# A change to a kernel

A Trainium2 kernel in raw Bass for eight cores. Each change is traced through the code before it is run; then its result is given, and at the end why.

## The inputs

From the reference program:

~~~python
kernel_name = 'mk_decoder_postln_d2_seqx_r8_d0ede3'
~~~

The reference program's inputs, by name, type and shape, before any split over the cores:

~~~text
x: float32 [16, 64, 512]
ctx_4096: float32 [16, 64, 512]
L0_attn_weight_qkv: float32 [6144, 512]
L0_attn_weight_proj: float32 [512, 4096]
L0_xattn_Wq: float32 [512, 512]
L0_xattn_bq: float32 [512]
L0_xattn_Wk: float32 [512, 512]
L0_xattn_bk: float32 [512]
L0_xattn_Wv: float32 [512, 512]
L0_xattn_bv: float32 [512]
L0_xattn_interference: float32 [16, 4, 4]
L0_xattn_amp: float32 [1]
L0_xattn_Wo: float32 [512, 512]
L0_xattn_bo: float32 [512]
L0_ffn_W_base: float32 [512, 512]
L0_ffn_b_base: float32 [512]
L0_ffn_W_router: float32 [8, 512]
L0_ffn_b_router: float32 [8]
L0_ffn_lora_A: float32 [8, 512, 16]
L0_ffn_lora_B: float32 [8, 16, 512]
L1_attn_Wq: float32 [4096, 512]
L1_attn_Wk: float32 [1024, 512]
L1_attn_Wv: float32 [1024, 512]
L1_attn_Wo: float32 [512, 4096]
L1_xattn_Wq: float32 [512, 512]
L1_xattn_bq: float32 [512]
L1_xattn_Wk: float32 [512, 128]
L1_xattn_bk: float32 [128]
L1_xattn_Wv: float32 [512, 128]
L1_xattn_bv: float32 [128]
L1_xattn_Wo: float32 [512, 512]
L1_xattn_bo: float32 [512]
L1_ffn_router_w: float32 [512, 16]
L1_ffn_router_b: float32 [16]
L1_ffn_router_bias: float32 [16]
L1_ffn_ew1: float32 [16, 512, 128]
L1_ffn_eb1: float32 [16, 128]
L1_ffn_ew2: float32 [16, 512, 128]
L1_ffn_eb2: float32 [16, 128]
L1_ffn_ew3: float32 [16, 128, 512]
L1_ffn_eb3: float32 [16, 512]
L1_ffn_sw1: float32 [512, 256]
L1_ffn_sb1: float32 [256]
L1_ffn_sw2: float32 [512, 256]
L1_ffn_sb2: float32 [256]
L1_ffn_sw3: float32 [256, 512]
L1_ffn_sb3: float32 [512]
~~~

## The kernel

This version passes the check below. Parts that the changes do not touch are left out, as marked.

~~~python
from contextlib import ExitStack
import numpy as np
import concourse.bass as bass
from concourse import mybir
F32 = mybir.dt.float32
F32R = mybir.dt.float32r
ALU = mybir.AluOpType
ACT = mybir.ActivationFunctionType
AX = mybir.AxisListType
CORES = 8
P = 128
SEQ_A, SEQ_B, DM = 16, 64, 512
# ... lines 13 to 16 left out
SB = SEQ_B
# ... lines 18 to 41 left out
class WeightStream:
# ... lines 43 to 72 left out
    def high(self, act, n):
# ... lines 74 to 77 left out
        self.nc.scalar.copy(self.w_hi[:, m % SPLIT_SLOTS, 0:w], self.raw[:, n % RAW_SLOTS, 0:w]).then_inc(self.hi_done, 1)
# ... lines 79 to 93 left out
class Core:
    def __init__(self, nc, ctx, d):
        self.nc, self.d = nc, d
        sb = lambda name, shape, dt=F32: ctx.enter_context(nc.sbuf_tensor(name, shape, dt))
# ... lines 98 to 102 left out
        self.bank = ctx.enter_context(nc.psum_tensor("banks", [P, 8, 512], F32))
        self.sem = lambda name: nc.alloc_semaphore(name=name)
        self.norm_semaphores = [self.sem("norm_" + name) for name in Norm.NAMES]
        self.cross_semaphores = [self.sem("cross_" + name) for name in CrossAttention.NAMES]
# ... lines 107 to 129 left out
class Norm:
    CHAIN = 6
    NAMES = ("step", "dev_done", "normed", "turned", "x_front_done", "x_back_done")
    def __init__(self, core, ctx, name, i, out_bank, turn_banks, out_done):
        self.core, self.nc, self.i = core, core.nc, i
        sb = lambda n, shape: ctx.enter_context(core.nc.sbuf_tensor(f"{name}_{n}", shape, F32))
# ... lines 136 to 139 left out
        self.out_done = out_done
        self.rows_done, self.rows_turned = [(a, KC * (i + 1)) for a in (self.normed, self.turned)]
    def rows(self, dve):
        nc, x = self.nc, self.core.x
        dve.wait_ge(*self.out_done)
# ... lines 145 to 162 left out
    def root(self, act, after=None):
# ... lines 164 to 172 left out
    def front(self, act):
        for k in range(KC - 1):
            act.wait_ge(self.turned, KC * self.i + k + 1)
            self.nc.scalar.copy(self.core.xT[:, k, :], self.turn_banks[k]).then_inc(self.x_front_done, 1)
# ... lines 177 to 187 left out
    def __init__(self, core, ctx, name, widths, rows={}):
# ... lines 189 to 201 left out
class ColumnAttention:
    def __init__(self, core, ctx):
        self.core, self.nc = core, core.nc
        sb = lambda name, shape, dt=F32, where=ctx: where.enter_context(core.nc.sbuf_tensor(f"l0a_{name}", shape, dt))
# ... lines 206 to 217 left out
        names = ("xq_loaded", "mask_loaded", "keys_loaded", "x_loaded", "q_done", "qT_hi_done", "qT_lo_done", "absorbed",
                 "qk_even_done", "qk_odd_done", "scores_done", "masked", "scores_turned", "top_done", "shifted", "exp_done",
                 "total_done", "inv_done", "prob_ready", "prob_turned", "probT_done",
                 "u_front_done", "u_back_done", "o_done", "o_hi_done", "o_lo_done", "out_done")
        (self.xq_loaded, self.mask_loaded, self.keys_loaded, self.x_loaded, self.q_done, self.qT_hi_done, self.qT_lo_done, self.absorbed,
         self.qk_even_done, self.qk_odd_done, self.scores_done, self.masked, self.scores_turned, self.top_done, self.shifted, self.exp_done,
         self.total_done, self.inv_done, self.prob_ready, self.prob_turned, self.probT_done,
         self.u_front_done, self.u_back_done, self.o_done, self.o_hi_done, self.o_lo_done, self.out_done) = map(sem, names)
# ... lines 226 to 235 left out
        for g in range(GROUPS):
            if g % 2 == 0:
                self.wv.append(block(BLOCK, (self.o_done, g + 2)))
            if g > 0:
                self.wo[g - 1] = [block(BLOCK, (self.out_done, 2 * g - 1 + h), split=True) for h in range(2)]
        self.wo[GROUPS - 1] = [block(BLOCK, (self.out_done, 2 * GROUPS - 1 + h), split=True) for h in range(2)]
        self.last = (self.out_done, 2 * GROUPS)
    def sync(self, sp):
        core, d = self.core, self.core.d
# ... lines 245 to 256 left out
    def tensor(self, pe):
        core, bank, stream = self.core, self.core.bank, self.core.stream
# ... lines 259 to 297 left out
        def turn_probs(q):
            pe.wait_ge(self.prob_ready, q + 1)
# ... lines 300 to 321 left out
        def values(g):
# ... lines 323 to 333 left out
            mm.then_inc(self.o_done, 1)
        def output(g):
            pe.wait_ge(self.o_lo_done, g + 1)
            for h in range(QPG):
# ... lines 338 to 342 left out
                if h % 2 == 1:
                    mm.then_inc(self.out_done, 1)
# ... lines 345 to 393 left out
    def scalar(self, act):
        nc, bank, stream = self.nc, self.core.bank, self.core.stream
        act.dma_start(self.core.xT[:].rearrange("p k n -> p (k n)"), self.core.d["xqT"]).then_inc(self.xq_loaded, 16)
        def read_absorbed(g):
            for c in (1, 3):
                act.wait_ge(self.absorbed, KC * g + c + 1)
                nc.scalar.copy(*self.absorbed_keys(g, c)).then_inc(self.qk_odd_done, 1)
        for g in range(GROUPS):
            act.wait_ge(self.q_done, g + 1)
            wait(act, self.absorbed, KC * (g - 1))
            nc.scalar.copy(self.qT_hi[:, g % 2], bank[:, g % 2, :]).then_inc(self.qT_hi_done, 1)
# ... lines 405 to 412 left out
        def read_probs(q):
            act.wait_ge(self.prob_turned, q + 1)
            nc.scalar.copy(*self.turned_probs(q)).then_inc(self.probT_done, 1)
        def read_averages(j):
            for i in (0, 1):
                act.wait_ge(self.averaged[i], j + 1)
                nc.scalar.copy(*self.averages(j, i)).then_inc(self.u_front_done, 1)
# ... lines 420 to 423 left out
                read_probs(q - 1)
        read_averages(0)
        read_probs(2)
        read_probs(3)
        for j in range(1, JS):
            read_averages(j)
        for n in self.wo[0]:
            stream.high(act, n)
        for g in range(GROUPS):
            act.wait_ge(self.o_done, g + 1)
            wait(act, self.out_done, 2 * (g - 1))
            nc.scalar.copy(*self.by_row(self.oT_hi, g)).then_inc(self.o_hi_done, 1)
            for n in self.next_outputs(g):
                stream.high(act, n)
    def vector_queries(self, dve):
        nc, bank, stream = self.nc, self.core.bank, self.core.stream
        nc.vector.memset(self.core.still[:], 0.0).then_inc(self.core.still_set, 1)
        def read_absorbed(g):
            for c in (0, 2):
                dve.wait_ge(self.absorbed, KC * g + c + 1)
                nc.vector.tensor_copy(*self.absorbed_keys(g, c)).then_inc(self.qk_even_done, 1)
        for g in range(GROUPS):
            dve.wait_ge(self.qT_hi_done, g + 1)
            nc.vector.tensor_tensor(self.qT_lo[:, g % 2], bank[:, g % 2, :], self.qT_hi[:, g % 2].bitcast(F32),
                                    ALU.subtract).then_inc(self.qT_lo_done, 1)
            if g % 2 == 0:
                stream.low(dve, self.wk[g // 2])
            if g > 0:
                read_absorbed(g - 1)
        read_absorbed(GROUPS - 1)
    def vector_softmax(self, dve):
        nc, bank = self.nc, self.core.bank
        def mask_scores(q):
            dve.wait_ge(self.scores_done, q + 1)
            wait(dve, self.scores_turned, q - 1)
            nc.vector.tensor_tensor(self.sT[:, q % 2], bank[:, q % 2, 0:2 * P].rearrange("p (j n) -> p j n", j=2),
                                    bcast(self.mask[:], 1, 2), ALU.add).then_inc(self.masked, 1)
        def shift(q):
            scores = bank[:, 2 + q % 2, 0:2 * P].rearrange("p (a b) -> p a b", b=PAIR_KEYS)
            dve.wait_ge(self.scores_turned, q + 1)
            nc.vector.tensor_reduce(self.top[:, q], scores, AX.X, ALU.max).then_inc(self.top_done, 1)
            dve.wait_ge(self.top_done, q + 1)
            nc.vector.tensor_tensor(self.prob[:, q], scores, bcast(self.top[:, q], 2, PAIR_KEYS), ALU.subtract).then_inc(self.shifted, 1)
        def row_totals(q):
            dve.wait_ge(self.exp_done, q + 1)
            nc.vector.tensor_reduce(self.total[:, q], self.prob[:, q], AX.X, ALU.add).then_inc(self.total_done, 1)
            dve.wait_ge(self.total_done, q + 1)
            nc.vector.reciprocal(self.inv[:, q], self.total[:, q]).then_inc(self.inv_done, 1)
        def read_averages(j):
            for i in (2, 3):
                dve.wait_ge(self.averaged[i], j + 1)
                nc.vector.tensor_copy(*self.averages(j, i)).then_inc(self.u_back_done, 1)
        dve.wait_ge(self.mask_loaded, 16)
        mask_scores(0)
        shift(0)
        for q in range(1, QUARTERS):
            mask_scores(q)
            row_totals(q - 1)
            shift(q)
        read_averages(0)
        row_totals(QUARTERS - 1)
        for j in range(1, JS):
            read_averages(j)
    def vector_values(self, dve):
        nc, stream = self.nc, self.core.stream
        for n in self.wo[0]:
            stream.low(dve, n)
        for g in range(GROUPS):
            dve.wait_ge(self.o_hi_done, g + 1)
            to, src = self.by_row(self.oT_lo, g)
            nc.vector.tensor_tensor(to, src, self.by_row(self.oT_hi, g)[0].bitcast(F32), ALU.subtract).then_inc(self.o_lo_done, 1)
            for n in self.next_outputs(g):
                stream.low(dve, n)
    def gpsimd(self, pool):
        nc = self.nc
        nc.gpsimd.memset(self.core.eps[:], EPS).then_inc(self.core.eps_set, 1)
        for q in range(QUARTERS):
            pool.wait_ge(self.inv_done, q + 1)
            nc.gpsimd.tensor_tensor(self.prob[:, q], self.prob[:, q], bcast(self.inv[:, q], 2, PAIR_KEYS), ALU.mult).then_inc(self.prob_ready, 1)
class CrossAttention:
# ... lines 504 to 510 stand in the diff
        self.places = 0 if mixed else 4
        self.W, self.U, self.D = DM // self.unit_rows // 2, P // self.unit_rows, 8 if mixed else 16
        if mixed:
            self.D = 1
# ... lines 515 to 521 stand in the diff
        self.Vmask = sb("Vmask", [P, 2, 2 * DM + 5 * self.D])
        self.prob = sb("prob", [P, 4, 8, SB])
        self.probT = sb("probT", [P, 3, 4, P])
        self.top, self.total, self.inv = [sb(n, [P, 4, 8]) for n in ("top", "total", "inv")]
        self.oT = sb("oT", [P, KC, P])
        self.row_mask, self.bo = small["row_mask"], small["bo"]
        self.biases = small["biases"][:].rearrange("p (i c) -> p i c", i=3)
        if mixed:
            self.inter, self.amp, self.same = small["inter"][:].rearrange("p (c j) -> p c j", c=KC), small["amp"], small["same"]
        else:
            self.v_bias = small["v_bias"]
# ... lines 533 to 539 stand in the diff
        if mixed:
            self.wq = [block(BLOCK, (self.q_done, 1)) for _ in range(2)]
            self.wv = [block(BLOCK, (self.v_done, 1)) for _ in range(2)]
        else:
            self.wv = [block(KC * P, (self.v_done, 2))]
            self.wq = [block(BLOCK, (self.q_done, 2)) for _ in range(2)]
        self.wo = [block(BLOCK, (self.out_done, self.once)) for _ in range(2)]
        self.last = (self.out_done, self.once)
    def unit(self, w, i):
        c, u = divmod(2 * w + i, self.U)
        return slice(u * self.unit_rows, (u + 1) * self.unit_rows), c
    def step(self, s):
        return (s, (0, 1)) if s < self.W - 1 else (self.W - 1, (s - self.W + 1,))
    def heads(self, a, s):
        w, units = self.step(s)
        return a[:, w % 4, 4 * units[0]:4 * units[-1] + 4]
    def turned(self, s):
        return self.core.bank[:, 4 if s < self.W else 0, :]
    def completes(self, w):
        return w * 2 // self.U if w >= 0 and (w + 1) * 2 % self.U == 0 else None
    def read_scores(self, w):
        return self.core.bank[:, 2 * (w % 2):2 * (w % 2) + 2, 0:4 * SB].rearrange("p i (u k) -> p i u k", u=4)
    def attended(self, c):
        return self.core.bank[:, 6 - c % 2, 0:P]
    def project_turned(self, pe, b, blocks, source, chunks=range(KC), features=range(KC), norm=None, first=None):
        banks = [b] * KC if isinstance(b, int) else b
        for k in chunks:
            if norm is not None:
                norm.ready(pe, k)
            if k % 2 == 0:
                self.core.stream.ready(pe, blocks[k // 2])
            for f in features:
                col = k % 2 * DM + f * P
                mm = pe.matmul(self.core.bank[:, banks[f], f * P:(f + 1) * P], self.core.stream.columns(blocks[k // 2], col, col + P),
                               source[:, k, :], start=k == 0 and (f == 0 or banks[f] != banks[f - 1]), stop=k == KC - 1, skip_group_check=True)
                if k == KC - 1 and f == first:
                    mm.then_inc(self.q_begun, 1)
        return mm
    def project_keys(self, pe):
        core = self.core
        pe.wait_ge(core.ctx_loaded, 16)
        self.project_turned(pe, 0, self.wk, core.ctx_raw).then_inc(self.k_done, 1)
    def project_values(self, pe, chunks=range(KC), features=range(KC)):
        core, bank = self.core, self.core.bank
        if self.mixed:
            mm = self.project_turned(pe, 6, self.wv, core.ctx_raw, chunks, features)
        else:
            mm = core.project(pe, bank[:, 1, 0:self.NV], self.wv, self.NV, source=core.ctx_raw, chunks=chunks)
        if chunks[-1] == KC - 1:
            mm.then_inc(self.v_done, 1)
    def mix_keys(self, pe):
        bank = self.core.bank
        pe.wait_ge(self.mix_step, 1 + 2 * KC)
        pe.wait_ge(self.kT_done, self.once)
        for c in range(KC):
            mm = pe.matmul(bank[:, 0, c * P:(c + 1) * P], self.mix[:, c, :], self.KT[:, c, :], start=True, stop=True, skip_group_check=True)
        mm.then_inc(self.k_mixed, 1)
    def mix_values(self, pe):
        bank = self.core.bank
        pe.wait_ge(self.vT_done, self.once)
        for c in range(KC):
            mm = pe.matmul(bank[:, 6, c * P:(c + 1) * P], self.VT[:, c, :], self.mix[:, c, :], start=True, stop=True, skip_group_check=True)
        mm.then_inc(self.v_mixed, 1)
    def tensor(self, pe, norm):
        core, bank = self.core, self.core.bank
        queries = self.Qmix if self.mixed else self.QT
        def scores(w):
            wait(pe, self.shifted, self.steps_past + w - 1)
            if self.mixed and w in (0, 4):
                pe.wait_ge(self.q_back_ready if w else self.q_front_ready, 1)
            if not self.mixed and w < 3:
                pe.wait_ge(self.qT_done, w + 3)
            for i in range(2):
                r, c = self.unit(w, i)
                for b in range(2):
                    mm = pe.matmul(bank[b * SB:(b + 1) * SB, 2 * (w % 2) + i, 0:4 * SB],
                                   queries[r, c, b * SB:(b + 1) * SB], self.Kmask[r, c, :, b * SB:(b + 1) * SB],
                                   start=True, stop=True, skip_group_check=True, tile_position=(r.start, b * SB))
            mm.then_inc(self.scores_done, 1)
        def turn_probs(s):
            w, units = self.step(s)
            if s < self.W:
                pe.wait_ge(self.prob_ready, self.past + s + 1)
# ... lines 623 to 629 left out
        def attend(s):
            w, units = self.step(s)
            pe.wait_ge(self.probT_ready, self.steps_past + s + 1)
            if s == 0:
                pe.wait_ge(self.v_masked, 2 * self.once)
            for b in range(2):
                for pair in range(2):
                    for i in units:
                        r, c = self.unit(w, i)
                        wait(pe, self.o_done, (self.once - 1) * KC + c - 1)
                        col = pair * DM + c * P
                        mm = pe.matmul(self.attended(c)[r, b * SB:(b + 1) * SB], self.Vmask[:, b, col + r.start:col + r.stop],
                                       self.probT[:, w % 3, 2 * i + pair, b * SB:(b + 1) * SB],
                                       start=pair == 0, stop=pair == 1, skip_group_check=True, tile_position=(0, r.start))
            mm.then_inc(self.av_done, 1)
        def output(c):
            if c is None:
                return
            pe.wait_ge(self.o_done, (self.once - 1) * KC + c + 1)
            mm = core.project(pe, bank[:, 7, :], self.wo, DM, start=False, source=self.oT, chunks=(c,))
            if c == KC - 1:
                mm.then_inc(self.out_done, 1)
        self.project_turned(pe, self.q_banks, self.wq, core.xT, (0, 1), norm=norm)
        if self.mixed:
            self.mix_keys(pe)
        self.project_turned(pe, self.q_banks, self.wq, core.xT, (2, 3), norm=norm, first=1 if self.mixed else 0).then_inc(self.q_done, 1)
        if self.mixed:
            self.project_values(pe, (0,), (0, 1))
            for h in range(2):
                pe.wait_ge(self.qT_done, h + 1)
                for c in (2 * h, 2 * h + 1):
                    mm = pe.matmul(bank[:, 4 + h, c % 2 * P:(c % 2 + 1) * P], self.mix[:, c, :], self.QT[:, c, :],
                                   start=True, stop=True, skip_group_check=True)
                mm.then_inc(self.q_mixed, 1)
            self.project_values(pe, (0,), (2, 3))
        else:
            core.busy(pe, 7, 2)
        pe.wait_ge(self.k_ready, self.once)
        scores(0)
        scores(1)
        if self.mixed:
            self.project_values(pe, (1, 2))
            scores(2)
            self.project_values(pe, (3,))
            scores(3)
            turn_probs(0)
            self.mix_values(pe)
            pe.wait_ge(self.x_biased, 1)
            core.residual(pe, bank[:, 7, :], True)
            scores(4)
            turn_probs(1)
            core.busy(pe, 5, 1)
            scores(5)
            core.busy(pe, 5, 1)
            turn_probs(2)
            core.busy(pe, 5, 2)
            attend(0)
            attend(1)
        else:
            pe.wait_ge(self.x_biased, 2)
            core.residual(pe, bank[:, 7, :], True)
            scores(2)
            core.busy(pe, 5, 5)
            scores(3)
            turn_probs(0)
            core.busy(pe, 5, 2)
        last = self.W - 1
        for w in range(3 if self.mixed else 1, last):
            if w + 3 < self.W:
                scores(w + 3)
            attend(w - 1)
            turn_probs(w)
            output(0 if self.mixed and w == 3 else self.completes(w - 1))
        turn_probs(last)
        turn_probs(last + 1)
        attend(last - 1)
        attend(last)
        attend(last + 1)
        output(self.completes(last - 1))
        output(KC - 1)
    def scalar_keys(self, act):
        nc, bank, stream = self.nc, self.core.bank, self.core.stream
        act.wait_ge(*self.small.loaded)
        if self.mixed:
            act.wait_ge(self.k_mixed, self.once)
            keys = bank[:, 0, :].rearrange("p (c n) -> p c n", c=KC)
        else:
            act.wait_ge(self.kT_done, self.once)
            keys = self.KT[:]
        for m in range(4):
            ins = nc.scalar.activation(self.Kmask[:, :, m, :], keys, ACT.Copy, scale=self.row_mask[:, m:m + 1])
# ... lines 721 to 727 stand in the diff
    def masked_v(self, b, m2):
        D, width = self.D, DM + 2 * self.D
# ... lines 730 to 736 stand in the diff
            src = v.rearrange("p (k d) -> p k d", d=D).unsqueeze(1).broadcast_to([SB, 2, P // D, D])
        return to[:, :, :, 0:D], src
    def scalar(self, act):
        nc, core, bank = self.nc, self.core, self.core.bank
        if self.mixed:
            self.scalar_keys(act)
            act.wait_ge(self.q_mixed, 2)
            nc.scalar.copy(self.Qmix[:, 2:4, :].rearrange("p c n -> p (c n)"), bank[:, 5, 0:2 * P]).then_inc(self.q_back_ready, 1)
        def read_probT(s):
            w, units = self.step(s)
            turned = slice(2 * units[0], 2 * units[-1] + 2)
            act.wait_ge(self.prob_turned, self.steps_past + s + 1)
            wait(act, self.av_done, self.steps_past + w - 2)
            nc.scalar.copy(self.probT[:, w % 3, turned], self.turned(s).rearrange("p (i n) -> p i n", i=4)[:, turned]).then_inc(self.probT_ready, 1)
        def exponent(s):
            act.wait_ge(self.shifted, self.steps_past + s + 1)
            nc.scalar.activation(self.heads(self.prob, s), self.heads(self.prob, s), ACT.Exp, scale=self.scale).then_inc(self.exp_done, 1)
        def read_attended(s):
            c = self.completes(self.step(s)[0])
            if s >= 0 and c is not None:
                act.wait_ge(self.av_done, self.steps_past + s + 1)
                nc.scalar.copy(self.oT[:, c, :], self.attended(c)).then_inc(self.o_done, 1)
        last = self.W - 1
        exponent(0)
        exponent(1)
        if self.mixed:
            act.wait_ge(self.v_done, 1)
            for c in range(KC):
                ins = nc.scalar.activation(self.VT[:, c, :], bank[:, 6, c * P:(c + 1) * P], ACT.Identity, bias=self.biases[:, 1, c:c + 1])
            ins.then_inc(self.vT_done, 1)
        for w in range(last):
            sooner = self.mixed and w in (1, 2)
            if not (self.mixed and w == 2):
                read_attended(w - 1)
            if sooner:
                exponent(w + 2)
            read_probT(w)
            if self.mixed and w == 2:
                read_attended(1)
            if w + 2 <= last and not sooner:
# ... lines 777 to 784 stand in the diff
        read_attended(last + 1)
    def vector_context(self, dve):
        nc, bank = self.nc, self.core.bank
        dve.wait_ge(*self.small.loaded)
        dve.wait_ge(self.k_done, self.once)
        self.add_bias(self.KT, 0, 0, range(KC)).then_inc(self.kT_done, 1)
        if not self.mixed:
            dve.wait_ge(self.v_done, self.once)
            nc.vector.tensor_tensor(self.v_rows[:], bank[:, 1, 0:P], self.v_bias[:], ALU.add).then_inc(self.v_read, 1)
    def build_mix(self, dve):
        nc, core = self.nc, self.core
        dve.wait_ge(*self.small.loaded)
        if self.mixed:
            nc.vector.tensor_scalar(self.inter, self.inter, self.amp[:, 0:1], 0.1, ALU.mult, ALU.mult).then_inc(self.mix_step, 1)
            dve.wait_ge(self.mix_step, 1)
            for c in range(KC):
                nc.vector.tensor_tensor(self.mix[:, c, :].rearrange("p (h j) -> p h j", j=4), bcast(self.same[:], 2, 4),
                                        bcast(self.inter[:, c], 1, 32), ALU.mult).then_inc(self.mix_step, 1)
                dve.wait_ge(self.mix_step, 2 + 2 * c)
                nc.vector.tensor_tensor(self.mix[:, c, :], self.mix[:, c, :], core.ident[:], ALU.add).then_inc(self.mix_step, 1)
    def add_bias(self, to, b, i, chunks):
        chunks = slice(chunks[0], chunks[-1] + 1)
        return self.nc.vector.tensor_tensor(to[:, chunks], self.core.bank[:, b, :].rearrange("p (c n) -> p c n", c=KC)[:, chunks],
                                            bcast(self.biases[:, i, chunks], 2, P), ALU.add)
    def vector(self, dve):
        nc, core, bank = self.nc, self.core, self.core.bank
        dve.wait_ge(self.q_begun, self.once)
        self.add_bias(self.QT, self.q_banks[0], 2, (0, 1) if self.mixed else (0,)).then_inc(self.qT_done, 1)
        dve.wait_ge(self.q_done, self.once)
        if not self.mixed:
            self.add_bias(self.QT, self.q_banks[1], 2, (1,)).then_inc(self.qT_done, 1)
        self.add_bias(self.QT, self.q_banks[3], 2, (2, 3)).then_inc(self.qT_done, 1)
        if self.mixed:
            dve.wait_ge(self.q_mixed, 1)
            nc.vector.tensor_copy(self.Qmix[:, 0:2, :].rearrange("p c n -> p (c n)"), bank[:, 4, 0:2 * P]).then_inc(self.q_front_ready, 1)
        def find_top(w):
            top = self.top[:, w % 4].rearrange("p (i u) -> p i u", i=2)
            dve.wait_ge(self.scores_done, self.past + w + 1)
            nc.vector.tensor_reduce(top, self.read_scores(w), AX.X, ALU.max).then_inc(self.top_done, 1)
        def shift(s):
            w, units = self.step(s)
            i = slice(units[0], units[-1] + 1)
            top = self.top[:, w % 4].rearrange("p (i u) -> p i u", i=2)[:, i]
            prob = self.prob[:, w % 4].rearrange("p (i u) k -> p i u k", i=2)[:, i]
            dve.wait_ge(self.top_done, self.past + w + 1)
            wait(dve, self.prob_turned, self.steps_past + w - 3)
            nc.vector.tensor_tensor(prob, self.read_scores(w)[:, i], bcast(top, 3, SB), ALU.subtract).then_inc(self.shifted, 1)
        def take_total(s):
            w = self.step(s)[0]
            dve.wait_ge(self.exp_done, self.steps_past + s + 1)
            nc.vector.tensor_reduce(self.heads(self.total, s), self.heads(self.prob, s), AX.X, ALU.add).then_inc(self.total_done, 1)
            dve.wait_ge(self.total_done, self.steps_past + s + 1)
            wait(dve, self.prob_ready, self.past + w - 3)
            nc.vector.reciprocal(self.heads(self.inv, s), self.heads(self.total, s)).then_inc(self.inv_done, 1)
        last = self.W - 1
        for w in range(self.W):
            find_top(w)
            if w > 0:
                take_total(w - 1)
            shift(w)
        shift(last + 1)
        take_total(last)
        take_total(last + 1)
        dve.wait_ge(self.inv_done, self.steps_past + last + 2)
        prob, inv = self.heads(self.prob, last + 1), self.heads(self.inv, last + 1)
        nc.vector.tensor_tensor(prob, prob, bcast(inv, 2, SB), ALU.mult).then_inc(self.last_ready, 1)
    def gpsimd(self, pool, norm_before):
        nc, core, stream = self.nc, self.core, self.core.stream
        pool.wait_ge(*self.before)
        nc.gpsimd.memset(self.Vmask[:], 0.0).then_inc(self.zeroed, 1)
        pool.wait_ge(*self.small.loaded)
        pool.wait_ge(*norm_before.rows_turned)
        nc.gpsimd.tensor_tensor(core.x[:], core.x[:], self.bo[:], ALU.add).then_inc(self.x_biased, 1)
        for s in range(self.W):
# ... lines 859 to 864 stand in the diff
        sb = lambda n, shape, dt=F32: ctx.enter_context(core.nc.sbuf_tensor(f"{name}_{n}", shape, dt))
        sem = lambda n: core.sem(f"{name}_{n}")
        self.base_bias, self.router_bias, self.inv_k = small["base_bias"], small["router_bias"], small["inv_k"]
        self.z, self.top, self.run, self.weight = [sb(n, [P, E0]) for n in ("z", "top", "run", "weight")]
        self.tau = sb("tau", [P, 1])
        self.hw, self.hwT = sb("hw", [P, P]), sb("hwT", [P, P])
        names = ("x_biased", "low_rank_done", "step", "hw_done", "hw_turned", "hwT_done", "base_done", "out_done")
        (self.x_biased, self.low_rank_done, self.step, self.hw_done, self.hw_turned, self.hwT_done,
         self.base_done, self.out_done) = map(sem, names)
        block = core.stream.block
        self.w_low = [block(BLOCK, (self.low_rank_done, 1))]
        self.w_base = [block(BLOCK, (self.base_done, 1)) for _ in range(2)]
        self.w_up = block(DM, (self.out_done, 1))
        self.last = (self.out_done, 1)
    def tensor(self, pe, norm):
        core, bank, stream = self.core, self.core.bank, self.core.stream
        core.project(pe, bank[:, 0, 0:2 * P], self.w_low, 2 * P, norm=norm).then_inc(self.low_rank_done, 1)
        core.project(pe, bank[:, 7, :], self.w_base, DM, stop=False).then_inc(self.base_done, 1)
        pe.wait_ge(self.x_biased, 1)
        core.residual(pe, bank[:, 7, :], False)
        pe.wait_ge(self.hw_done, 1)
        pe.transpose(bank[:, 1, 0:P], self.hw[:], core.ident[:]).then_inc(self.hw_turned, 1)
        pe.wait_ge(self.hwT_done, 1)
        stream.ready(pe, self.w_up)
        pe.matmul(bank[:, 7, :], self.hwT[:], stream.columns(self.w_up, 0, DM), start=False, stop=True,
                  skip_group_check=True).then_inc(self.out_done, 1)
    def scalar(self, act):
        nc, bank = self.nc, self.core.bank
        act.wait_ge(self.hw_turned, 1)
        nc.scalar.copy(self.hwT[:], bank[:, 1, 0:P]).then_inc(self.hwT_done, 1)
    def vector(self, dve):
        nc, bank = self.nc, self.core.bank
        def link(n, instruction):
            instruction.then_inc(self.step, 1)
            dve.wait_ge(self.step, n)
        dve.wait_ge(*self.small.loaded)
        dve.wait_ge(self.low_rank_done, 1)
        logits = bank[:, 0, P:2 * P].rearrange("p (e r) -> p e r", r=R0)[:, :, 0]
        link(1, nc.vector.tensor_tensor(self.z[:], logits, self.router_bias[:], ALU.add))
        link(2, nc.vector.max(self.top[:], self.z[:]))
        link(3, nc.vector.tensor_scalar(self.run[:, 0:1], self.top[:, 0:1], -1.0, None, ALU.add))
        for k in range(1, E0):
            link(k + 3, nc.vector.tensor_tensor(self.run[:, k:k + 1], self.run[:, k - 1:k], self.top[:, k:k + 1], ALU.add))
        link(E0 + 3, nc.vector.tensor_tensor(self.run[:], self.run[:], self.inv_k[:], ALU.mult))
        link(E0 + 4, nc.vector.tensor_reduce(self.tau[:], self.run[:], AX.X, ALU.max))
        link(E0 + 5, nc.vector.tensor_scalar(self.weight[:], self.z[:], self.tau[:, 0:1], 0.0, ALU.subtract, ALU.max))
        nc.vector.tensor_tensor(self.hw[:].rearrange("p (e r) -> p e r", r=R0), bank[:, 0, 0:P].rearrange("p (e r) -> p e r", r=R0),
                                bcast(self.weight[:], 2, R0), ALU.mult).then_inc(self.hw_done, 1)
    def gpsimd(self, pool, norm_before):
        nc, core = self.nc, self.core
        pool.wait_ge(*self.small.loaded)
        pool.wait_ge(*norm_before.rows_turned)
        nc.gpsimd.tensor_tensor(core.x[:], core.x[:], self.base_bias[:], ALU.add).then_inc(self.x_biased, 1)
class RowAttention:
    NQK = (QPG + 1) * P
    def __init__(self, core, ctx, before, small):
        self.core, self.nc, self.before, self.small = core, core.nc, before, small
        sb = lambda name, shape, dt=F32: ctx.enter_context(core.nc.sbuf_tensor(f"l1a_{name}", shape, dt))
        sem = lambda name: core.sem(f"l1a_{name}")
        self.cos, self.sin = small["cos"], small["sin"]
        self.mask_r, self.ident_r = sb("mask_r", [P, SB], F32R), sb("ident_r", [P, P], F32R)
        self.by_cos, self.by_sin, self.qkT = [sb(n, [P, 2, self.NQK]) for n in ("by_cos", "by_sin", "qkT")]
        self.v = sb("v", [P, 3, 2, HD])
        self.prob = sb("prob", [P, 2, QPG, SB])
        self.top, self.total, self.inv = [sb(n, [P, 2, QPG]) for n in ("top", "total", "inv")]
        self.probT = sb("probT", [P, 2, 2, P])
        self.oT_hi, self.oT_lo = [sb(n, [P, 2, QPG, P], F32R) for n in ("oT_hi", "oT_lo")]
        names = ("mask_rounded", "wq_used", "proj_done", "rope_read", "rope_done", "v_done", "scores_done", "top_done", "shifted", "exp_done",
                 "total_done", "inv_done", "prob_ready", "prob_turned", "probT_done", "av_done", "o_hi_done", "o_lo_done", "out_done")
        (self.mask_rounded, self.wq_used, self.proj_done, self.rope_read, self.rope_done, self.v_done, self.scores_done, self.top_done, self.shifted,
         self.exp_done, self.total_done, self.inv_done, self.prob_ready, self.prob_turned, self.probT_done, self.av_done,
         self.o_hi_done, self.o_lo_done, self.out_done) = map(sem, names)
        block = core.stream.block
        self.wq, self.wkv, self.wo = {}, {}, {}
        for g in range(GROUPS + 2):
            if g < GROUPS:
                self.wq[g] = [block(BLOCK, (self.wq_used, 2 * g + h + 1)) for h in range(2)]
                self.wkv[g] = block(BLOCK, (self.proj_done, g + 1))
            if g >= 2:
                self.wo[g - 2] = [block(BLOCK, (self.out_done, 2 * (g - 2) + h + 1), split=True) for h in range(2)]
        self.last = (self.out_done, 2 * GROUPS)
# ... lines 946 to 948 left out
    def tensor(self, pe, cross, norm):
        core, bank, stream = self.core, self.core.bank, self.core.stream
# ... lines 951 to 974 left out
        def scores(g):
            pe.wait_ge(self.rope_done, g + 1)
            wait(pe, self.shifted, g)
            pe.matmul(bank[:, 4, 0:QPG * SB].rearrange("p (h n) -> p h n", h=QPG), self.ident_r[:], bcast(self.mask_r[:], 1, QPG),
                      start=True, stop=False, skip_group_check=True)
            for h in range(QPG):
                for b in range(2):
                    mm = pe.matmul(bank[b * SB:(b + 1) * SB, 4, h * SB:(h + 1) * SB],
                                   self.qkT[:, g % 2, h * P + b * SB:h * P + (b + 1) * SB],
                                   self.qkT[:, g % 2, QPG * P + b * SB:QPG * P + (b + 1) * SB],
                                   start=False, stop=h == QPG - 1, skip_group_check=True)
            mm.then_inc(self.scores_done, 1)
        def turn_probs(g):
            pe.wait_ge(self.prob_ready, g + 1)
# ... lines 989 to 993 left out
        def attend(g):
# ... lines 995 to 997 left out
            for b in range(2):
                for odd in range(2):
                    rows = slice(odd * SB, (odd + 1) * SB)
                    to = bank[:, 2 + odd, 0:2 * P].rearrange("p (j b n) -> p j b n", j=2, b=2)[:, :, b, :]
                    mm = pe.matmul(to, self.v[rows, g % 3, odd ^ b, :], self.probT[rows, g % 2, :, b * SB:(b + 1) * SB],
                                   start=b == 0, stop=True, skip_group_check=True, tile_position=(odd * SB, 0))
                    if b == 1:
                        mm.then_inc(self.av_done, 1)
        def output(g, halves=range(2)):
            pe.wait_ge(self.o_lo_done, g + 1)
            for half in halves:
# ... lines 1009 to 1013 left out
                mm.then_inc(self.out_done, 1)
# ... lines 1015 to 1038 left out
    def scalar(self, act, cross):
        nc, bank, stream = self.nc, self.core.bank, self.core.stream
        def read_v(g):
# ... lines 1042 to 1044 left out
            nc.scalar.copy(self.v[:, g % 3, 0, :], v)
            nc.scalar.copy(self.v[0:SB, g % 3, 1, :], v[SB:P])
            nc.scalar.copy(self.v[SB:P, g % 3, 1, :], v[0:SB]).then_inc(self.v_done, 1)
        def read_attended(g):
            act.wait_ge(self.av_done, 2 * (g + 1))
            wait(act, self.out_done, 2 * (g - 1))
            nc.scalar.copy(*self.attended(self.oT_hi, g)).then_inc(self.o_hi_done, 1)
        act.wait_ge(*self.small.loaded)
        nc.scalar.copy(self.mask_r[:], self.small["mask"][:])
        nc.scalar.copy(self.ident_r[:], self.core.ident[:]).then_inc(self.mask_rounded, 1)
        read_v(0)
        read_v(1)
        for g in range(GROUPS):
# ... lines 1058 to 1065 left out
            nc.scalar.copy(self.probT[:, g % 2].rearrange("p j n -> p (j n)"), bank[:, 5, 0:2 * P]).then_inc(self.probT_done, 1)
# ... lines 1067 to 1071 left out
    def vector(self, dve, cross):
        nc, bank, stream = self.nc, self.core.bank, self.core.stream
# ... lines 1074 to 1089 left out
        for g in range(GROUPS):
            if g > 0:
                low_attended(g - 1)
            scores = bank[:, 4, 0:QPG * SB].rearrange("p (h n) -> p h n", h=QPG)
# ... lines 1094 to 1097 left out
            nc.vector.tensor_tensor(self.prob[:, g % 2], scores, bcast(self.top[:, g % 2], 2, SB), ALU.subtract).then_inc(self.shifted, 1)
# ... lines 1099 to 1101 left out
            wait(dve, self.prob_ready, g - 1)
# ... lines 1103 to 1108 left out
    def gpsimd(self, pool):
# ... lines 1110 to 1116 left out
        for g in range(GROUPS):
            pool.wait_ge(self.inv_done, g + 1)
            nc.gpsimd.tensor_tensor(self.prob[:, g % 2], self.prob[:, g % 2], bcast(self.inv[:, g % 2], 2, SB),
                                    ALU.mult).then_inc(self.prob_ready, 1)
            if g + 2 < GROUPS:
                rope_add(g + 2)
class RoutedExperts:
    STEPS = 1 + E1 // QUAD
    def __init__(self, core, ctx, name, before, small):
        self.core, self.nc, self.before, self.small = core, core.nc, before, small
        sb = lambda n, shape, dt=F32: ctx.enter_context(core.nc.sbuf_tensor(f"{name}_{n}", shape, dt))
# ... lines 1128 to 1132 left out
        self.cmp, self.same = sb("cmp", [P, E1, E1]), sb("same", [P, E1, E1])
# ... lines 1134 to 1136 left out
        names = ("x_biased", "r_done", "step", "exp_done", "gate_turned", "gateT_read", "h_done", "a1_done", "a2_done",
                 "silu_done", "hid_done", "h_turned", "hT_hi_done", "hT_lo_done", "y_done")
        (self.x_biased, self.r_done, self.step, self.exp_done, self.gate_turned, self.gateT_read, self.h_done,
# ... lines 1140 to 1152 left out
    def tensor(self, pe, norm):
        core, bank, stream = self.core, self.core.bank, self.core.stream
# ... lines 1155 to 1182 left out
        for s in range(self.STEPS):
# ... lines 1184 to 1187 left out
            if s == 0:
                pe.wait_ge(self.x_biased, 1)
# ... lines 1190 to 1196 left out
    def scalar(self, act):
        nc, bank, stream = self.nc, self.core.bank, self.core.stream
        act.wait_ge(self.step, 3)
        nc.scalar.activation(self.score[:], self.score[:], ACT.Exp).then_inc(self.exp_done, 1)
        for s in range(self.STEPS):
# ... lines 1202 to 1208 left out
            nc.scalar.copy(self.hT_hi[:, s % 2, 0:n], bank[:, 4 + s % 2, 0:n]).then_inc(self.hT_hi_done, 1)
            if s == 1:
                act.wait_ge(self.gate_turned, 1)
                nc.scalar.copy(self.gateT[:], bank[0:E1, 6, P:2 * P]).then_inc(self.gateT_read, 1)
    def vector(self, dve):
        nc, bank = self.nc, self.core.bank
# ... lines 1215 to 1234 left out
        def product(s):
# ... lines 1236 to 1242 left out
            for e in range(QUAD):
                h, expert = slice(e * P, (e + 1) * P), QUAD * (s - 1) + e
                ins = nc.vector.scalar_tensor_tensor(out=self.hid[:, s % 2, h], in0=self.a1[:, s % 2, h],
                                                     scalar=self.gate[:, expert:expert + 1], in1=self.a2[:, s % 2, h],
                                                     op0=ALU.mult, op1=ALU.mult)
            ins.then_inc(self.hid_done, 1)
# ... lines 1249 to 1283 left out
    def gpsimd(self, pool, norm_before):
        nc, core = self.nc, self.core
        pool.wait_ge(*self.small.loaded)
        pool.wait_ge(*norm_before.rows_turned)
        nc.gpsimd.tensor_tensor(core.x[:], core.x[:], self.sb3[:], ALU.add).then_inc(self.x_biased, 1)
def build(nc, d, out):
    with ExitStack() as ctx:
        core = Core(nc, ctx, d)
# ... lines 1292 to 1298 left out
        small_a1 = Constants(core, ctx, "l1a", {"mask": SB, "cos": SB, "sin": SB})
# ... lines 1300 to 1496 left out
    seen = (i[:, None] % PAIR_KEYS // SEQ_A == column[None, :]) & (i[:, None] % SEQ_A <= position[None, :])
# ... lines 1498 to 1542 left out
~~~

## The check

Each version is built for the chip and then run in the instruction-level simulator with its race detector on. The run must end, and the outputs must be finite and agree with the reference within bounds. A version can fail by a data race, a semaphore race, a deadlock, NaN or inf, wrong values, a read of memory that it has not written, or a refusal by the build. The simulator fills memory that was never written with NaN and refuses most reads of bytes that still belong to an earlier tile. The race detector takes semaphore waits and drains, with what follows from them, as order. Queue order serves between TensorE's matmuls and transposes, except in the row-tile case below; on another engine it does not order a compute instruction's write after an earlier compute instruction's read, whatever the distance. It also counts as data races, when nothing orders them, two engines on one PSUM bank and 32-partition quadrant, reads included; two matmuls from different row tiles of one tiling mode into one bank and quadrant; and two Pool instructions in which different Q7 cores both read or both write the same 16 partitions, the cores being counted from each operand's start partition. A wait on an engine's compute instruction covers its earlier compute instructions. Most reads of SBUF or PSUM bytes last written under another tensor's name are refused, padding included.

## Change 1, to the kernel above

~~~diff
--- before.py
+++ after.py
@@ -504,7 +504,7 @@
     NAMES = ("mix_step", "k_done", "v_done", "q_done", "v_read", "kT_done", "vT_done", "qT_done", "k_mixed", "v_mixed", "q_mixed", "k_ready",
              "q_front_ready", "q_back_ready", "zeroed", "v_masked", "scores_done", "top_done", "shifted", "exp_done", "total_done",
              "inv_done", "prob_ready", "last_ready", "prob_turned", "probT_ready", "av_done", "o_done", "out_done",
-             "x_biased", "q_begun")
+             "x_biased", "q_begun", "v_copied")
     def __init__(self, core, ctx, name, mixed, before, small, mix=None):
         self.core, self.nc, self.mixed, self.before, self.small, self.mix = core, core.nc, mixed, before, small, mix
         self.unit_rows, self.q_banks = (32, (1, 1, 3, 3)) if mixed else (64, (2, 4, 4, 4))
@@ -515,7 +515,7 @@
         self.scale = float(8 if mixed else 16) ** -0.5
         sb = lambda n, shape, dt=F32: ctx.enter_context(core.nc.sbuf_tensor(f"{name}_{n}", shape, dt))
         self.NV = DM if mixed else P
-        self.v_rows = sb("v_rows", [P, P])
+        self.v_rows = sb("v_rows", [P, self.NV])
         self.KT, self.VT, self.QT = [sb(n, [P, KC, P]) for n in ("KT", "VT", "QT")]
         self.Kmask = sb("Kmask", [P, KC, 4, P])
         self.Qmix = sb("Qmix", [P, KC, P]) if mixed else None
@@ -533,7 +533,7 @@
         (self.mix_step, self.k_done, self.v_done, self.q_done, self.v_read, self.kT_done, self.vT_done, self.qT_done, self.k_mixed, self.v_mixed,
          self.q_mixed, self.k_ready, self.q_front_ready, self.q_back_ready, self.zeroed, self.v_masked, self.scores_done, self.top_done, self.shifted,
          self.exp_done, self.total_done, self.inv_done, self.prob_ready, self.last_ready, self.prob_turned, self.probT_ready, self.av_done,
-         self.o_done, self.out_done, self.x_biased, self.q_begun) = core.cross_semaphores
+         self.o_done, self.out_done, self.x_biased, self.q_begun, self.v_copied) = core.cross_semaphores
         self.once, self.past, self.steps_past = (1, 0, 0) if mixed else (2, DM // 32 // 2, DM // 32 // 2 + 1)
         block = core.stream.block
         self.wk = [block(BLOCK, (self.k_done, self.once)) for _ in range(2)]
@@ -721,7 +721,7 @@
         ins.then_inc(self.k_ready, 1)
     def scalar_values(self, act, batch):
         act.wait_ge(self.zeroed, self.once)
-        act.wait_ge(*((self.v_mixed, 1) if self.mixed else (self.v_read, 1)))
+        act.wait_ge(self.v_read, 1)
         for m2 in range(2):
             ins = self.nc.scalar.copy(*self.masked_v(batch, m2))
         ins.then_inc(self.v_masked, 1)
@@ -730,7 +730,7 @@
         rows = self.Vmask[m2 * SB:(m2 + 1) * SB, b, D * m2:D * m2 + 2 * width]
         to = rows.rearrange("p (pair q) -> p pair q", pair=2)[:, :, 0:DM].rearrange("p pair (k r) -> p pair k r", r=4 * D)
         if self.mixed:
-            v = self.core.bank[b * SB:(b + 1) * SB, 6, :]
+            v = self.v_rows[b * SB:(b + 1) * SB, :]
             src = v.rearrange("p (k pair m d) -> p pair k m d", pair=2, m=2, d=D)[:, :, :, m2]
         else:
             v = self.v_rows[b * SB:(b + 1) * SB, 0:P]
@@ -777,8 +777,9 @@
                 exponent(w + 2)
             if w + 2 == last:
                 exponent(last + 1)
-            if self.mixed and w < 2:
-                self.scalar_values(act, w)
+            if self.mixed and w == 0:
+                act.wait_ge(self.v_mixed, 1)
+                nc.scalar.copy(self.v_rows[:], bank[:, 6, :]).then_inc(self.v_copied, 1)
         read_probT(last)
         read_probT(last + 1)
         read_attended(last - 1)
@@ -859,6 +860,13 @@
             prob, inv = self.heads(self.prob, s), self.heads(self.inv, s)
             pool.wait_ge(self.inv_done, self.steps_past + s + 1)
             nc.gpsimd.tensor_tensor(prob, prob, bcast(inv, 2, SB), ALU.mult).then_inc(self.prob_ready, 1)
+            if self.mixed and s < 2:
+                pool.wait_ge(self.prob_ready, s + 1)
+                pool.wait_ge(self.v_copied, 1)
+                for m2 in range(2):
+                    ins = nc.gpsimd.tensor_copy(*self.masked_v(s, m2))
+                ins.then_inc(self.v_masked, 1)
+                pool.wait_ge(self.v_masked, s + 1)
 class LowRankExperts:
     def __init__(self, core, ctx, name, before, small):
         self.core, self.nc, self.before, self.small = core, core.nc, before, small
~~~

### Trace

1. The hunks, in order.
- `NAMES` gains `"v_copied"` at the end.
- `v_rows` becomes `[P, self.NV]`: 512 wide when mixed (2048 bytes a partition instead of 512), still 128 wide otherwise.
- The tuple unpacking gains `self.v_copied` at the end.
- After its wait on `zeroed`, `scalar_values` now waits only `v_read >= 1`.
- `masked_v`, mixed branch: the source moves from PSUM bank 6 to `v_rows`.
- ScalarE loop: the mixed `scalar_values` calls at w = 0 and 1 go; at w = 0 a wait on `v_mixed` and a copy bank 6 -> `v_rows` come, incrementing `v_copied`.
- `gpsimd`: for mixed s = 0, 1, waits on `prob_ready` and `v_copied`, two `tensor_copy` into `Vmask`, an increment of `v_masked` and a wait on it.

2. Do names and shapes still match? Both lists end in x_biased, q_begun, v_copied, and `cross_semaphores` is built from `NAMES`, so the unpacking has equal lengths. The space growth is 1536 bytes a partition in the mixed instance; the total cannot be formed from the printed lines. One more semaphore is taken; those printed stay below the 256 on the core, of which some are reserved.

3. Shapes of `masked_v` when mixed, with D = 1, SB = 64, DM = 512. Width is 514 and `Vmask` has 1029 columns. For m2 = 1 the slice is 1:1029, which just fits. `to` is [64, 2, 128, 4] cut to [64, 2, 128, 1]. The source of 512 columns splits as k = 128, pair = 2, m = 2, d = 1, and `[:, :, :, m2]` gives [64, 2, 128, 1]. Equal shapes. The copy bank 6 -> `v_rows` keeps every column, so the values are the ones formerly read from PSUM.

4. Is the Pool operand legal? Bank 6 would not have been: the Trainium skill's PSUM page says GpSimd cannot touch PSUM. Here both operands are SBUF, F32, with three free dims, at most. Input starts at partition 64b and output at 64·m2, so two of the four copies shift by 64 partitions. The check counts cores from each operand's start partition, which leaves room for a shifted operand; the Trainium skill does not say that such a shift is refused.

5. Who writes `v_rows` first? In the mixed instance only ScalarE does, all 128 partitions and 512 columns, with `v_copied` on that instruction. Pool reads after `pool.wait_ge(self.v_copied, 1)`. In the other instance `vector_context` writes `v_rows[:]` from 128 columns and increments `v_read`, and `scalar_values` waits that. Every byte read has a writer under that name.

6. Is the memset of `Vmask` ordered before the Pool copies? ScalarE used to wait `zeroed`; Pool now does not. The memset writes partitions 64 to 127 with cores 4 to 7, while a copy with output start 64 writes them with cores 0 to 3. That pair would be a race if only queue order stood between. But `pool.wait_ge(self.prob_ready, s + 1)` waits the multiply of the same trip, and a wait on an engine's compute instruction covers its earlier compute instructions, so the memset is finished.

7. Multiply against copy, reads. The multiply reads partitions 64 to 127 with cores 4 to 7. At s = 1 the copies read `v_rows` from start 64 with cores 0 to 3, a different assignment on the same partitions. The same `prob_ready` wait, here 2, separates them. In the other direction, copy s = 0 against multiply s = 1, `pool.wait_ge(self.v_masked, s + 1)` separates them. After s = 1 the wait for 2 does it for the multiply of s = 2 and all later Pool work.

8. Between the two copies of one trip there is no wait. At s = 0 both read 0 to 63 with cores 0 to 3; one writes 0 to 63, the other 64 to 127. At s = 1 both read 64 to 127, again with cores 0 to 3, and the writes are disjoint as before. No partition gets two cores in the same direction.

9. Bank 6. PE writes it in `mix_values`, then ScalarE copies after `act.wait_ge(self.v_mixed, 1)`. The next PE write is `attend(0)`, since `attended(0)` is bank 6; between them PE uses bank 7 (`residual`), banks 0 to 3 (`scores`), 4 (`turned`) and `core.busy` on 5, whose body is left out. `attend(0)` waits `v_masked >= 2`; Pool made those increments after seeing `v_copied`. The read of bank 6 therefore ends before the write begins. The earlier ScalarE reads into `VT` precede `vT_done`, which `mix_values` waits.

10. Can the new waits form a circle? Trip 0: Pool multiplies, `prob_ready` = 1, then blocks on `v_copied`. PE passes scores(3), which needs `shifted` = 2, then `turn_probs(0)` with `prob_ready` = 1, and `mix_values` with `vT_done`. ScalarE does `read_probT(0)`, exponent(2), which needs `shifted` = 3 (VectorE at w = 2, `exp_done` = 2 only), then waits `v_mixed` and copies. Pool goes on. PE's `turn_probs(1)` needs `prob_ready` = 2, and `mix_values` stands before it in PE's queue, so nothing there waits on Pool first.

11. Trip 1: `inv_done` = 2 comes from `take_total(1)` at VectorE's w = 2. Pool multiplies, copies, `v_masked` = 2. `turn_probs(2)` needs `prob_ready` = 3, after exponent(2). PE's `attend(0)` then finds `v_masked` = 2 and `probT_ready` = 1. ScalarE at w = 1 runs exponent(3), with `shifted` = 4, and `read_probT(1)`; at w = 2 exponent(4), with `shifted` = 5, which needs scores(4) and `prob_turned` = 1. `read_attended(1)` wants `av_done` = 2 from attend(1). From s = 2 to the last Pool trip s = 7 the loop is the old one. No circle.

12. Semaphore counts. `v_masked` rises by 2 from Pool in the mixed instance and by 2 from ScalarE in the other; PE's waits are 2 and 4 (`2 * self.once`). Can ScalarE's third increment reach Pool's wait for 2? `scalar_values` waits `zeroed >= 2`, which Pool supplies only in its second call, after both its waits. PE's mixed wait precedes the second instance's `v_done` in what is printed; the calls in `build` are left out. `prob_ready` is raised by Pool alone, 8 per instance, so the wait s + 1 names its own multiply when `past` is 0. `v_copied` has a single increment and a single value waited for.

13. Weighing. No fault stands. The riskiest new access is the Pool copy into `Vmask` with cores counted from partition 64, against memset and multiply by other cores; `pool.wait_ge(self.prob_ready, s + 1)` before and `pool.wait_ge(self.v_masked, s + 1)` after close it. Residual doubt lies in the space total and in the left-out calls. The forecast is a pass.

Verdict before the run: it passes the check (chance of passing: 86 in 100).

### Result

The version passed the check.

## Why change 1 passed

A near version failed with a data race:

~~~text
RaceCondition: Serialization hazard (Pool instruction with Q7 core 0 writing SBUF partitions 64-79 then Pool instruction with Q7 core 4 writing SBUF partitions 64-79): the earlier instruction is Pool instruction #15 and engine Pool is only synchronized with Pool instructions through #13 when the current instruction issues; two Q7 cores both reading, or both writing, the same 16 SBUF partitions at the same time can corrupt data and hang the Pool engine (seen on trn2 hardware). Make the Pool engine wait for the earlier instruction's completion before it issues the current one.
Earlier instruction:
[cut]
~~~

From that version to this one:

~~~diff
--- before.py
+++ after.py
@@ -862,9 +862,10 @@
             nc.gpsimd.tensor_tensor(prob, prob, bcast(inv, 2, SB), ALU.mult).then_inc(self.prob_ready, 1)
             if self.mixed and s < 2:
-                pool.wait_ge(self.zeroed, 1)
+                pool.wait_ge(self.prob_ready, s + 1)
                 pool.wait_ge(self.v_copied, 1)
                 for m2 in range(2):
                     ins = nc.gpsimd.tensor_copy(*self.masked_v(s, m2))
                 ins.then_inc(self.v_masked, 1)
+                pool.wait_ge(self.v_masked, s + 1)
 class LowRankExperts:
     def __init__(self, core, ctx, name, before, small):
~~~

The weak place is the Pool queue, where `nc.gpsimd.tensor_copy(*self.masked_v(s, m2))` now stands between multiplies whose cores are counted from a different start partition. For m2 = 1 the output starts at partition 64, so core 0 writes partitions 64-79; the memset of `Vmask` and the multiply of `prob`, starting at 0, use core 4 there. The message states the rule: two cores both reading, or both writing, the same 16 partitions must be separated by a completion wait. The GPSIMD page of the Trainium skill agrees that consecutive Pool instructions are no barrier between cores.

`pool.wait_ge(self.prob_ready, s + 1)` finishes the multiply before the copies, and `pool.wait_ge(self.v_masked, s + 1)` finishes the copies before the next multiply. The near version waited for `zeroed`, which covers the memset, and for `v_copied`, which also covers the multiply of s = 0, since PE runs `turn_probs(0)` before `mix_values`. Nothing there covered the multiply of s = 1 before the copies of s = 1, and there was no wait after the copies. Its message has core 0 writing 64-79 first and core 4 second, with Pool synchronized only through #13 when #15 is the earlier instruction. With the multiply of s = 0 as #13 and the two copies as #14 and #15, that is the m2 = 1 copy of s = 0 followed by the multiply of s = 1, the pair the added `v_masked` wait closes. The added `prob_ready` wait closes the opposite order, multiply then copy, which stood open only at s = 1; that fault alone was not run.

On a chip. No chip run of this version is shown, and a pass in the simulator leaves that open.

The trace in hindsight. Steps 6 to 8 decided it: they name the core mapping from partition 64 and both waits that separate it. Step 7 speaks only of reads, and in reads the copies of s = 0, which start at partition 0, do not conflict with the multiply of s = 1; the near version's message shows that the `v_masked` wait is needed there for writes. One step is inexact: step 10 says exponent(2) "needs `shifted` = 3 (VectorE at w = 2, `exp_done` = 2 only)"; before shift(2), VectorE also runs find_top(2), which needs `scores_done` = 3, and `take_total(1)` contains a wait on `total_done` = 2. The first is met by scores(2), ahead of `mix_values` on PE, and the second by VectorE's own reduction, so no circle follows. Step 12 is wrong that `prob_ready` rises by 8 per instance: `W` is 8 when mixed but 4 in the other instance, whose `unit_rows` is 64; the new wait runs only in the mixed one, so nothing turns on it. The pass settles the space total and the semaphore count; steps 9 and 12 rested partly on left-out `core.busy` and `build`.

To carry over. When work is moved onto Pool with operands at a different start partition from its neighbours, count the Q7 cores per 16 partitions for reads and writes, and look for a completion wait both before and after the moved instructions.
